# A change to a kernel

A Trainium2 kernel in raw Bass. Each change is traced through the code before it is run; then its result is given, and at the end why.

## The inputs

The reference program's inputs, by name, type and shape:

~~~text
x: float32 [16, 128, 256]
ctx_512: float32 [16, 128, 128]
itok_BxS2xS_0_7: int32 [16, 128, 128]
L0_attn_Wq: float32 [256, 256]
L0_attn_bq: float32 [256]
L0_attn_Wk: float32 [256, 256]
L0_attn_bk: float32 [256]
L0_attn_Wv: float32 [256, 256]
L0_attn_bv: float32 [256]
L0_attn_Wo: float32 [256, 256]
L0_attn_bo: float32 [256]
L0_xattn_proj_in: float32 [8, 512, 256]
L0_xattn_proj_out: float32 [8, 256, 512]
L0_ffn_weight: float32 [256, 256]
~~~

## The kernel

This version passes the check below. Parts that the changes do not touch are left out, as marked.

~~~python
from contextlib import ExitStack
import concourse.bass as bass
from concourse import mybir
ALU = mybir.AluOpType
ACT = mybir.ActivationFunctionType
AX_X = mybir.AxisListType.X
F32 = mybir.dt.float32
BF16 = mybir.dt.bfloat16
F16 = mybir.dt.float16
I32 = mybir.dt.int32
P = 128
BATCH, SEQ, D = 16, 128, 256
HEADS = 16
DH = D // HEADS
TOPK = 32
EXPERTS, HIDDEN = 8, 512
CD = D // P
CH = HIDDEN // P
UB = 2
UT = UB * SEQ
UNITS = BATCH // UB
HG = P // DH
GROUPS = HEADS // HG
TILES = UB * GROUPS
QB = P // HG
BLOCKS = SEQ // QB
FREE_BLOCKS = TOPK // QB
HALF = BLOCKS // 2
STRIP = 32
STRIPS = [slice(i, i + STRIP) for i in range(0, P, STRIP)]
SH = STRIP // DH
VW = DH + 1
SCALE = DH ** -0.5
EPS = 1e-5
MASKED = -1e30
TAKEN = -3e38
ROUND = 1.5 * 2.0 ** 23
QPOS, QNEG = 7, 8
RING_STEPS = 2 * EXPERTS
STAGED = 2
EXPONENT = 1 << 23
def keys(j):
    return QB * (j + 1)
def pitch(half):
    return QB * (HALF * (half + 1) - 1)
def score_at(j):
    half, i = divmod(j, HALF)
    return (HI_FROM if half else 0) + pitch(half) * i
def prob_at(j):
    return 64 * j if j < HALF else 64 * HALF + P * (j - HALF)
P_COLS = prob_at(BLOCKS)
SEL_FROM = prob_at(FREE_BLOCKS)
HI_FROM = pitch(0) * (HALF - 1) + keys(HALF - 1)
S_COLS = HI_FROM + pitch(1) * (HALF - 1) + keys(BLOCKS - 1)
LO_FROM = 512 - HI_FROM
ROUNDS = TOPK // 8
STAGES = 2 * ROUNDS - 1
SEL_GROUP = (BLOCKS - FREE_BLOCKS) // 2
SEL_STEPS = 2 * STAGES
def expert_steps():
    steps = [("L1", 0, 0), ("L1", 0, 1)]
    for e in range(1, EXPERTS):
        steps += [("L1", e, 0), ("L2", e - 1, 0), ("L1", e, 1), ("L2", e - 1, 1)]
    return steps + [("L2", EXPERTS - 1, 0), ("L2", EXPERTS - 1, 1)]
SLOTS = 4 * EXPERTS
STEADY = {
# ... lines 67 to 77 left out
FIRST = STEADY | {
# ... lines 79 to 87 left out
SECOND = STEADY | {
# ... lines 89 to 96 left out
LAST = STEADY | {
# ... lines 98 to 105 left out
PREP_SLOTS = 6.0
PREP = {
# ... lines 108 to 110 left out
TILE_STEPS = (("pe", "scores"), ("act", "copy_scores"), ("act", "exp"), ("dve", "keep"), ("pe", "attend"),
              ("dve", "normalise"))
UNIT_STEPS = (
# ... lines 114 to 122 left out
PREP_STEPS = (("sp", "load_w"), ("act", "w_squares"), ("pe", "w_sum"), ("dve", "w_scale"), ("act", "w_high"),
              ("pool", "w1_low"), ("pool", "w2_low"))
def build_schedule():
    placed = []
    def put(slot, engine, name, v, *args):
        placed.append((slot, (engine, name, v, args)))
    for v in range(UNITS):
        at = FIRST if v == 0 else SECOND if v == 1 else LAST if v == UNITS - 1 else STEADY
        base = SLOTS * v
        for i, (kind, e, z) in enumerate(expert_steps()):
            s = base + at["experts"] + i
            put(s, "pe", kind, v, e, z)
            if kind == "L1":
                put(s + at["relu"], "act", "relu", v, e, z)
                put(s + at["h_low"], "pool", "h_low", v, e, z)
            elif z == 1:
                put(s + at["gate_out"], "act", "gate_out", v, e)
                put(s + at["gated_add"], "pool", "gated_add", v, e)
        for k in range(TILES):
            tile = base + SLOTS // TILES * k + at[f"shift{k}"]
            put(tile, "dve", "first_max", v, k)
            for r in range(STAGES):
                put(tile + at["select"] + r // 2 * at["pace"], "dve", "select", v, k, r)
            for engine, name in TILE_STEPS:
                put(tile + at[name], engine, name, v, k)
            for half, n in enumerate(("", "2")):
                put(tile + at["turn_probs" + n], "pe", "turn_probs", v, k, half)
                put(tile + at["copy_probs" + n], "act", "copy_probs", v, k, half)
            put(base + at["spread_q"] + k, "pool", "spread_q", v, k)
        for b in range(UB):
            put(base + at["gate_sums"] + b, "dve", "gate_sums", v, b)
        for engine, name in UNIT_STEPS:
            put(base + at[name], engine, name, v)
    for e in range(EXPERTS):
        for engine, name in PREP_STEPS:
# ... lines 158 to 161 left out
    for engine, name in (("act", "ffn_abs"), ("pe", "ffn_sum"), ("dve", "ffn_ternary")):
        put(PREP[name], engine, name, 0)
    return [step for _, step in sorted(placed, key=lambda x: x[0])]
SCHEDULE = build_schedule()
def decoder_layer(nc, x, xt, ctx_w, itok, wqt, bq, wkt, bk, wvt, bv, wot, bo, w1t, w2t, ffnt,
                  c_ident, c_hadamard, c_causal, c_heads, out):
    with ExitStack() as stack:
        def sb(name, shape, dt=F32):
            return stack.enter_context(nc.sbuf_tensor(name, shape, dt))
        def sem(name):
            return stack.enter_context(nc.semaphore(name))
        def bank(name):
            return stack.enter_context(nc.psum_tensor(name, [P, 512], F32))
# ... lines 175 to 193 left out
        ident_h = sb("ident_h", [P, P], BF16)
        causal = sb("causal", [P, HALF * QB])
        causal_h = sb("causal_h", [P, HALF * QB], BF16)
        head_mask = sb("head_mask", [P, SH])
        ones = sb("ones", [P, P])
        minus_half = sb("minus_half", [P, UB])
        xt_sb = sb("xt_sb", [P, CD, UT])
        qt_sb = sb("qt_sb", [P, GROUPS, UT])
        kt_sb = sb("kt_sb", [P, GROUPS, UT])
        q_spread = sb("q_spread", [P, TILES, BLOCKS, SH, QB])
        v_sb = sb("v_sb", [P, UB * HEADS, VW])
        s_sb = sb("s_sb", [P, 2, S_COLS])
# ... lines 206 to 209 left out
        p_sb = sb("p_sb", [P, 2, P_COLS])
        pt_sb = sb("pt_sb", [P, 2, HG, BLOCKS, QB])
        rsum = sb("rsum", [P, HG])
        o_sb = sb("o_sb", [P, UB, D])
# ... lines 214 to 245 left out
        ps_s = stack.enter_context(nc.psum_tensor("ps_s", [P, 1024], F32))
        ps_e = ps_s[:, 1024 - (P_COLS - SEL_FROM):1024]
        ps_pt, ps_misc = bank("ps_pt"), bank("ps_misc")
        ps_z = [bank("ps_z0"), bank("ps_z1")]
# ... lines 250 to 284 left out
        MISC = {
# ... lines 286 to 292 left out
        def walk(engine, step, eng):
            for e, name, v, args in SCHEDULE:
                if e == engine:
                    step(name, v, *args)
        def wait(eng, s, value):
            if value > 0:
                eng.wait_ge(s, value)
# ... lines 300 to 302 left out
            def rows(a):
                return a.rearrange("(c p) n -> p c n", p=P)
            def load_xt(v):
                for read in (q_ready, k_ready, v_ready):
                    wait(sp, read, v)
                sp.dma_start(xt_sb[:, :, :], rows(xt)[:, :, v * UT:(v + 1) * UT]).then_inc(s_xt, 16)
# ... lines 309 to 346 left out
        CONSTS = 5 * 16
        @block.gpsimd
        def _(pool):
            nc.gpsimd.memset(minus_half[:, :], -0.5)
            nc.gpsimd.memset(ones[:, :], 1.0)
            nc.gpsimd.memset(v_sb[:, :, DH:VW], 1.0)
            nc.gpsimd.memset(pt_sb[:, :, :, :, :], 0.0).then_inc(pool_const, 1)
            pool.wait_ge(s_const, CONSTS)
            def step(name, v, *args):
                if name == "spread_q":
# ... lines 357 to 361 left out
                    nc.gpsimd.tensor_tensor(
                        q_spread[:, k, :, :, :], q_in.broadcast_to([P, BLOCKS, SH, QB]),
                        head_mask[:, :].rearrange("p (a h c) -> p a h c", a=1, c=1).broadcast_to([P, BLOCKS, SH, QB]),
                        ALU.mult).then_inc(spread_ready, 1)
                elif name == "x_plus_bo":
# ... lines 367 to 390 left out
                    nc.gpsimd.tensor_tensor(lo[:, e, :, :], raw[:, e % STAGED, :, :], hi[:, e, :, :],
                                            ALU.subtract).then_inc(ready, 1)
                elif name == "gated_add":
                    e, = args
                    pool.wait_ge(go_done, EXPERTS * v + e + 1)
                    prev = x1 if e == 0 else acc
                    wait(pool, acc_done, EXPERTS * v + e)
                    if e == 0:
                        wait(pool, x2_ready, v)
                    nc.gpsimd.tensor_tensor(acc[:, :, :], go_sb[:, e % 2, :, :], prev[:, :, :], ALU.add)\
                        .then_inc(acc_done, 1)
                elif name == "ffn_residual":
                    pool.wait_ge(f_scaled, v + 1)
                    wait(pool, out_ready, v)
                    nc.gpsimd.tensor_tensor(t3[:, :, :], f_sb[:, :, :], x2[:, :, :], ALU.add).then_inc(t3_ready, 1)
                elif name in ("rstd1", "rstd2", "rstd3"):
                    i = int(name[-1]) - 1
                    pool.wait_ge(stat_step[i], 2 * (v + 1))
                    pool.sem_inc(pool_held, 1)
                    nc.gpsimd.tensor_scalar(var_eps[:, i, :], meanvar[:, i, :, 1], EPS, None, ALU.add)\
                        .then_inc(eps_added[i], 1)
                    pool.wait_ge(eps_added[i], v + 1)
                    nc.gpsimd.tensor_tensor(rstd[:, i, :], var_eps[:, i, :], minus_half[:, :], ALU.pow)\
                        .then_inc(rstd_ready[i], 1)
            walk("pool", step, pool)
        @block.scalar
        def _(act):
            act.wait_ge(s_const, CONSTS)
            act.activation(ident_h[:, :], ident[:, :], ACT.Copy)
            act.activation(causal_h[:, :], causal[:, :], ACT.Copy).then_inc(cast_done, 1)
            def step(name, v, *args):
                n = TILES * v + args[0] if name in ("exp", "copy_scores", "copy_probs") else None
                if name == "copy_q" or name == "copy_k":
                    ready, dst, bias, copied = ((q_ready, qt_sb, bq_sb, q_copied) if name == "copy_q"
                                                else (k_ready, kt_sb, bk_sb, k_copied))
                    act.wait_ge(ready, v + 1)
                    if name == "copy_q":
                        wait(act, spread_ready, TILES * v)
                    else:
                        wait(act, s_ready, TILES * v)
                    for g in range(GROUPS):
                        last = act.activation(dst[:, g, :], ps_misc[:, g * UT:(g + 1) * UT], ACT.Identity,
                                              bias=bias[:, g:g + 1])
                    last.then_inc(copied, 1)
                elif name == "copy_v":
                    act.wait_ge(v_ready, v + 1)
                    wait(act, pv_ready, TILES * v)
                    act.activation(v_sb[:, :, 0:DH], ps_misc[:, :].rearrange("p (h d) -> p h d", d=DH), ACT.Copy)\
                        .then_inc(v_copied, 1)
                elif name == "copy_scores":
                    k, = args
                    wait(act, p_ready, n - 1)
                    act.wait_ge(s_ready, n + 1)
                    act.activation(s_sb[:, k % 2, :], ps_s[:, LO_FROM:LO_FROM + S_COLS], ACT.Copy).then_inc(s_copied, 1)
                elif name == "exp":
                    k, = args
                    act.wait_ge(max_ready, n + 1)
                    act.sem_inc(act_held, 1)
                    act.activation(neg_max[:, k % 2, :], top8[:, k % 2, :, 0], ACT.Copy, scale=-SCALE)\
                        .then_inc(nmax_ready, 1)
                    act.wait_ge(nmax_ready, n + 1)
                    wait(act, pt_ready, 2 * n - 2)
                    if n < TILES * UNITS - 1:
                        act.wait_ge(s_copied, n + 2)
                    for j in range(BLOCKS):
                        m, at = QB * (j + 1), prob_at(j)
                        dst = p_sb[:, k % 2, at:at + m] if j < FREE_BLOCKS else ps_e[:, at - SEL_FROM:at - SEL_FROM + m]
                        last = act.activation(dst, s_sb[:, k % 2, score_at(j):score_at(j) + m], ACT.Exp,
                                              bias=neg_max[:, k % 2, j:j + 1], scale=SCALE)
                    last.then_inc(e_ready, 1)
                elif name == "copy_probs":
                    k, half = args
                    rows = P if half else P // 2
                    act.wait_ge(pt_ready, 2 * n + half + 1)
                    wait(act, pv_ready, n - 1)
                    act.activation(
                        pt_sb[0:rows, k % 2, :, HALF * half:HALF * (half + 1), :].rearrange("p h j q -> p j h q"),
                        ps_pt[0:rows, :].rearrange("p (j h q) -> p j h q", h=HG, q=QB), ACT.Copy)\
                        .then_inc(pt_copied, 1)
                elif name == "copy_ot":
                    act.wait_ge(ot_ready, v + 1)
                    if v == 0:
                        act.wait_ge(s_vo, 64)
                    for c in range(CD):
                        last = act.activation(ot_sb[:, c, :], ps_misc[:, c * UT:(c + 1) * UT], ACT.Identity,
                                              bias=bv_sb[:, c:c + 1])
                    last.then_inc(ot_copied, 1)
                elif name in ("x1t_high", "x2t_high"):
                    ready, dst, done = ((x1t_ready, x1t_hi, x1t_high) if name == "x1t_high"
                                        else (x2t_ready, x2t_hi, x2t_high))
                    act.wait_ge(ready, v + 1)
                    act.activation(dst[:, :, :], ps_misc[:, :].rearrange("p (c t) -> p c t", c=CD), ACT.Copy)\
                        .then_inc(done, 1)
                elif name == "relu":
                    e, z = args
                    i = RING_STEPS * v + 2 * e + z
                    act.wait_ge(l1_done, i + 1)
                    wait(act, l2_done, RING_STEPS * v + 2 * e - 2)
                    act.activation(h_hi[:, e % 2, 2 * z:2 * z + 2, :],
                                   ps_z[z][:, :].rearrange("p (c t) -> p c t", c=2), ACT.Relu)\
                        .then_inc(relu_done, 1)
                    wait(act, h_low_done, i - 1)
                    act.activation(h_raw[:, z, :, :],
                                   ps_z[z][:, :].rearrange("p (c t) -> p c t", c=2), ACT.Relu)\
                        .then_inc(relu_done, 1)
                elif name == "gate_out":
                    e, = args
                    act.wait_ge(l2_done, RING_STEPS * v + 2 * e + 2)
                    if e == 0:
                        act.wait_ge(gate_ready, v + 1)
                    wait(act, acc_done, EXPERTS * v + e - 1)
                    for b in range(UB):
                        last = act.activation(go_sb[:, e % 2, b, :], ps_o[e % 2][:, b * D:(b + 1) * D], ACT.Copy,
                                              scale=gate[:, b, e:e + 1])
                    last.then_inc(go_done, 1)
                elif name == "ffn_abs":
                    act.wait_ge(s_ffnw, 32)
                    act.activation(tmp_a[:, :, :], ffn_sb[:, :, :], ACT.Abs).then_inc(ffn_abs, 1)
                    act.activation(had_h[:, :, :], had_sb[:, :, :], ACT.Copy).then_inc(had_cast, 1)
                elif name == "w_squares":
                    e, = args
                    act.wait_ge(w_loaded[e % STAGED], 32 * (e // STAGED + 1))
                    act.activation(w1_hi[:, e, :, :], w1_raw[:, e % STAGED, :, :], ACT.Square,
                                   accum_out=w_sq[:, e, 0:1])
                    act.activation(w2_hi[:, e, :, :], w2_raw[:, e % STAGED, :, :], ACT.Square,
                                   accum_out=w_sq[:, e, 1:2]).then_inc(w_squared, 1)
                elif name == "w_high":
                    e, = args
                    act.wait_ge(w_step, 3 * (e + 1))
                    act.activation(w1_hi[:, e, :, :], w1_raw[:, e % STAGED, :, :], ACT.Copy,
                                   scale=w_pow[:, e, 0:1]).then_inc(w_high_ready, 1)
                    act.activation(w2_hi[:, e, :, :], w2_raw[:, e % STAGED, :, :], ACT.Copy,
                                   scale=w_pow[:, e, 1:2]).then_inc(w_high_ready, 1)
                elif name == "to_q4":
                    act.wait_ge(quant_step, 4 * (v + 1))
                    act.activation(q4[:, :, :], clipped[:, :, :], ACT.Copy, bias=-ROUND).then_inc(q4_ready, 1)
                elif name == "copy_q4t":
                    act.wait_ge(q4t_ready, v + 1)
                    act.activation(q4t[:, :, :], misc_h[:, 0:CD * UT].rearrange("p (c t) -> p c t", c=CD), ACT.Copy)\
                        .then_inc(q4t_copied, 1)
            walk("act", step, act)
        @block.tensor
        def _(pe):
            misc_before = [None]
            def take_misc(name, v, k=0):
                if misc_before[0] is not None:
                    s, per_unit, count, v0, k0 = misc_before[0]
                    pe.wait_ge(s, v0 * per_unit + count(k0))
                misc_before[0] = (*MISC[name], v, k)
            def project(w, ready):
                for g in range(GROUPS):
                    for c in range(CD):
                        last = pe.matmul(ps_misc[:, g * UT:(g + 1) * UT], w[:, c, g * P:(g + 1) * P],
                                         xt_sb[:, c, :], start=c == 0, stop=c == CD - 1)
                last.then_inc(ready, 1)
            def rows_by(lhs_parts, rhs, ready):
                terms = [(lhs, c) for c in range(CD) for lhs in lhs_parts]
                for b in range(UB):
                    for n, (lhs, c) in enumerate(terms):
                        last = pe.matmul(ps_misc[:, b * D:(b + 1) * D], lhs[:, c, b * SEQ:(b + 1) * SEQ],
                                         rhs[:, c, :], start=n == 0, stop=n == len(terms) - 1)
                last.then_inc(ready, 1)
            def turn(src, idn, ready, dst):
                for c in range(CD):
                    for b in range(UB):
                        last = pe.transpose(dst[:, c * UT + b * SEQ:c * UT + (b + 1) * SEQ],
                                            src[:, b, c * P:(c + 1) * P], idn[:, :])
                last.then_inc(ready, 1)
            def step(name, v, *args):
                if name in MISC:
                    take_misc(name, v, *args)
                if name == "q":
                    pe.wait_ge(s_xt, 16 * (v + 1))
                    project(wq_sb, q_ready)
                elif name == "k":
                    pe.wait_ge(s_xt, 16 * (v + 1))
                    project(wk_sb, k_ready)
                elif name == "v":
                    pe.wait_ge(s_xt, 16 * (v + 1))
                    if v == 0:
                        pe.wait_ge(s_vo, 64)
                    rows_by([xt_sb], wv_sb, v_ready)
                elif name == "ffn_sum":
                    pe.wait_ge(pool_const, 1)
                    pe.wait_ge(ffn_abs, 1)
                    for c in range(CD):
                        last = pe.matmul(ps_o[1][:, 0:D], ones[:, :], tmp_a[:, c, :], start=c == 0, stop=c == CD - 1)
                    last.then_inc(ffn_sum, 1)
                elif name == "scores":
                    k, = args
                    n = TILES * v + k
                    b, g = divmod(k, GROUPS)
                    if n == 0:
                        pe.wait_ge(cast_done, 1)
                    pe.wait_ge(spread_ready, n + 1)
                    pe.wait_ge(k_copied, v + 1)
                    wait(pe, p_ready, n - 1)
                    wait(pe, s_copied, n)
                    wait(pe, s_zeroed, 1)
                    pe.sem_inc(pe_held, 1)
                    for half in range(2):
                        for i in range(HALF):
                            j = HALF * half + i
                            to = LO_FROM + score_at(j)
                            for at in STRIPS:
                                pe.matmul(ps_s[at, to:to + keys(j)],
                                          q_spread[at, k, j, :, :].rearrange("p h q -> p (h q)"),
                                          kt_sb[at, g, b * SEQ:b * SEQ + keys(j)], start=i == 0, stop=True,
                                          skip_group_check=True)
                    for half in range(2):
                        to, step_by = LO_FROM + score_at(HALF * half) + keys(HALF * half), pitch(half) + QB
                        for at in STRIPS:
                            own = ps_s[at, to - step_by:to + (HALF - 1) * step_by].rearrange("p (i c) -> p i c", i=HALF)
                            last = pe.matmul(own[:, :, step_by - QB:step_by], ident_h[at, at],
                                             causal_h[at, :].rearrange("p (i c) -> p i c", i=HALF),
                                             start=False, stop=True, skip_group_check=True)
                    last.then_inc(s_ready, 1)
                elif name == "turn_probs":
                    k, half = args
                    n = TILES * v + k
                    pe.wait_ge(p_ready, n + 1)
                    wait(pe, pt_copied, 2 * n + half)
                    for i in range(HALF):
                        at = prob_at(HALF * half + i)
                        last = pe.transpose(ps_pt[:, i * P:(i + 1) * P], p_sb[:, k % 2, at:at + P], ident[:, :])
                    last.then_inc(pt_ready, 1)
                elif name == "attend":
                    k, = args
                    n = TILES * v + k
                    b, g = divmod(k, GROUPS)
                    pe.wait_ge(pt_copied, 2 * n + 2)
                    pe.wait_ge(v_copied, v + 1)
                    for h in range(HG):
                        for half in range(2):
                            rows = slice(HALF * QB * half, HALF * QB * (half + 1))
                            last = pe.matmul(ps_misc[rows, h * VW:(h + 1) * VW],
                                             pt_sb[:, k % 2, h, HALF * half:HALF * (half + 1), :]
                                             .rearrange("p j q -> p (j q)"),
                                             v_sb[:, b * HEADS + g * HG + h, :], start=True, stop=True)
                    last.then_inc(pv_ready, 1)
                elif name == "turn_o":
                    pe.wait_ge(o_ready, TILES * (v + 1))
                    turn(o_sb, ident, ot_ready, ps_misc)
                elif name == "out_proj":
                    pe.wait_ge(ot_copied, v + 1)
                    rows_by([ot_sb], wo_sb, y_ready)
                elif name == "turn_x1":
                    pe.wait_ge(x1_ready, v + 1)
                    turn(x1, ident, x1t_ready, ps_misc)
                elif name == "L1":
                    e, z = args
                    i = RING_STEPS * v + 2 * e + z
                    if e == 0 and z == 0:
                        pe.wait_ge(x1t_low, v + 1)
                    if v == 0:
                        pe.wait_ge(w1_low_ready, e + 1)
                    wait(pe, relu_done, 2 * i - 2)
                    for d in range(2):
                        at = (2 * z + d) * P
                        terms = [(w, x, c) for c in range(CD) for w, x in ((w1_lo, x1t_hi), (w1_hi, x1t_lo),
                                                                           (w1_hi, x1t_hi))]
                        for n, (w, x, c) in enumerate(terms):
                            last = pe.matmul(ps_z[z][:, d * UT:(d + 1) * UT], w[:, e, c, at:at + P], x[:, c, :],
                                             start=n == 0, stop=n == len(terms) - 1)
                    last.then_inc(l1_done, 1)
                elif name == "L2":
                    e, b = args
                    i = RING_STEPS * v + 2 * e + b
                    if v == 0:
                        pe.wait_ge(w2_low_ready, e + 1)
                    pe.wait_ge(h_low_done, RING_STEPS * v + 2 * e + 2)
                    wait(pe, go_done, EXPERTS * v + e - 1)
                    if v == 0 and e == 0:
                        pe.wait_ge(w_step, 3 * EXPERTS - 2)
                        pe.wait_ge(ffn_prep, 1)
                    terms = [(h, w, c) for c in range(CH) for h, w in ((h_lo, w2_hi), (h_hi, w2_lo), (h_hi, w2_hi))]
                    for n, (h, w, c) in enumerate(terms):
                        last = pe.matmul(ps_o[e % 2][:, b * D:(b + 1) * D],
                                         h[:, e % 2, c, b * SEQ:(b + 1) * SEQ], w[:, e, c, :],
                                         start=n == 0, stop=n == len(terms) - 1)
                    last.then_inc(l2_done, 1)
                elif name == "w_sum":
                    e, = args
                    if e == 0:
                        pe.wait_ge(pool_const, 1)
                    pe.wait_ge(w_squared, e + 1)
                    wait(pe, w_step, 3 * e - 2)
                    pe.matmul(ps_o[0][:, 0:2], ones[:, :], w_sq[:, e, :], start=True, stop=True)\
                        .then_inc(w_summed, 1)
                elif name == "turn_x2":
                    pe.wait_ge(x2_ready, v + 1)
                    turn(x2, ident, x2t_ready, ps_misc)
                elif name == "hadamard":
                    pe.wait_ge(x2t_low, v + 1)
                    pe.wait_ge(had_cast, 1)
                    rows_by([x2t_lo, x2t_hi], had_h, xh_ready)
                elif name == "turn_q4":
                    pe.wait_ge(q4_ready, v + 1)
                    turn(q4, ident_h, q4t_ready, misc_h)
                elif name == "ffn":
                    pe.wait_ge(q4t_copied, v + 1)
                    pe.wait_ge(ffn_prep, 3)
                    rows_by([q4t], tern_sb, f_ready)
            pe.wait_ge(s_qk, 32)
            walk("pe", step, pe)
        @block.vector
        def _(dve):
            V = nc.vector
            def layernorm_stats(i, src, v):
                for b in range(UB):
                    last = V.bn_stats(stats[:, i, b, :], src[:, b, :])
                last.then_inc(stat_step[i], 1)
                dve.wait_ge(stat_step[i], 2 * v + 1)
                dve.sem_inc(dve_held, 1)
                for b in range(UB):
                    last = V.bn_aggr(meanvar[:, i, b, :], stats[:, i, b, :])
                last.then_inc(stat_step[i], 1)
            def layernorm_apply(i, dst, src, v, ready):
                dve.wait_ge(rstd_ready[i], v + 1)
                dve.sem_inc(dve_held, 1)
                for b in range(UB):
                    last = V.tensor_scalar(dst[:, b, :], src[:, b, :], meanvar[:, i, b, 0:1], rstd[:, i, b:b + 1],
                                           ALU.subtract, ALU.mult)
                last.then_inc(ready, 1)
            def step(name, v, *args):
                if name == "first_max":
                    k, = args
                    n = TILES * v + k
                    dve.wait_ge(s_copied, n + 1)
                    wait(dve, e_ready, n - 1)
                    dve.sem_inc(dve_held, 1)
                    for j in range(BLOCKS):
                        last = V.max(top8[:, k % 2, j, :],
                                     s_sb[:, k % 2, score_at(j):score_at(j) + QB * (j + 1)])
                    last.then_inc(max_ready, 1)
                elif name == "select":
                    k, r = args
                    n = TILES * v + k
                    if r == 0:
                        dve.wait_ge(max_ready, n + 1)
                        wait(dve, p_ready, n)
                    for i, j in enumerate(range(FREE_BLOCKS, BLOCKS)):
                        m = QB * (j + 1)
                        t = taken[:, prob_at(j):prob_at(j) + m]
                        if r > 0 and i % SEL_GROUP == 0:
                            dve.wait_ge(sel_step, SEL_STEPS * n + 2 * (r - 1) + i // SEL_GROUP + 1)
                        if i % SEL_GROUP == 0:
                            dve.sem_inc(dve_held, 1)
                        if r % 2 == 1:
                            last = V.max(next8[:, j, :], t)
                        elif r == 0:
                            last = V.match_replace(t, top8[:, k % 2, j, :],
                                                   s_sb[:, k % 2, score_at(j):score_at(j) + m], TAKEN)
                        else:
                            last = V.match_replace(t, next8[:, j, :], t, TAKEN)
                        if i % SEL_GROUP == SEL_GROUP - 1:
                            last.then_inc(sel_step, 1)
                elif name == "keep":
                    k, = args
                    n = TILES * v + k
                    dve.wait_ge(e_ready, n + 1)
                    dve.wait_ge(sel_step, SEL_STEPS * (n + 1))
                    wait(dve, pt_ready, 2 * n - 2)
                    V.scalar_tensor_tensor(p_sb[:, k % 2, SEL_FROM:P_COLS], taken[:, SEL_FROM:P_COLS], TAKEN, ps_e,
                                           ALU.is_equal, ALU.mult).then_inc(p_ready, 1)
                elif name == "normalise":
                    k, = args
                    n = TILES * v + k
                    b, g = divmod(k, GROUPS)
                    dve.wait_ge(pv_ready, n + 1)
                    wait(dve, ot_ready, v)
                    pv = ps_misc[:, 0:HG * VW].rearrange("p (h c) -> p h c", c=VW)
                    V.reciprocal(rsum[:, :], pv[:, :, DH]).then_inc(rsum_ready, 1)
                    dve.wait_ge(rsum_ready, n + 1)
                    V.tensor_tensor(o_sb[:, b, g * P:(g + 1) * P].rearrange("p (h c) -> p h c", c=DH),
                                    pv[:, :, 0:DH],
                                    rsum[:, :].rearrange("p (h a) -> p h a", a=1).broadcast_to([P, HG, DH]),
                                    ALU.mult).then_inc(o_ready, 1)
                elif name == "ln1_stats":
                    dve.wait_ge(y_ready, v + 1)
                    dve.wait_ge(xb_ready, v + 1)
                    wait(dve, x1_ready, v)
                    V.tensor_tensor(t1[:, :, :], ps_misc[:, :].rearrange("p (b n) -> p b n", b=UB),
                                    xb_sb[:, :, :], ALU.add).then_inc(t1_ready, 1)
                    dve.wait_ge(t1_ready, v + 1)
                    layernorm_stats(0, t1, v)
                elif name == "ln1_apply":
                    wait(dve, x1t_ready, v)
                    wait(dve, acc_done, EXPERTS * (v - 1) + 1)
                    layernorm_apply(0, x1, t1, v, x1_ready)
                elif name == "gate_sums":
                    b, = args
                    dve.wait_ge(s_ctx, 32 * (v + 1))
                    for e in range(EXPERTS):
                        last = V.scalar_tensor_tensor(gate_part[:, b, e, :], itok_sb[:, b, :], float(e),
                                                      ctx_sb[:, b, :], ALU.is_equal, ALU.mult,
                                                      accum_out=gate_raw[:, b, e:e + 1])
                    last.then_inc(gate_summed, 1)
                elif name == "gate_scale":
                    dve.wait_ge(gate_summed, UB * (v + 1))
                    dve.wait_ge(w_undo_step, 2)
                    wait(dve, go_done, EXPERTS * v)
                    undo = w_undo[:, :].rearrange("p (b e) -> p b e", b=1).broadcast_to([P, UB, EXPERTS])
                    V.tensor_tensor(gate[:, :, :], gate_raw[:, :, :], undo, ALU.mult).then_inc(gate_ready, 1)
                elif name in ("x1t_low", "x2t_low"):
                    high, hi, lo, done = ((x1t_high, x1t_hi, x1t_lo, x1t_low) if name == "x1t_low"
                                          else (x2t_high, x2t_hi, x2t_lo, x2t_low))
                    dve.wait_ge(high, v + 1)
                    V.tensor_tensor(lo[:, :, :], ps_misc[:, :].rearrange("p (c t) -> p c t", c=CD), hi[:, :, :],
                                    ALU.subtract).then_inc(done, 1)
                elif name == "ffn_ternary":
                    dve.wait_ge(ffn_sum, 1)
                    V.tensor_scalar(wscale[:, :], ps_o[1][:, 0:D], 1.0 / D, 1e-5, ALU.mult, ALU.max)\
                        .then_inc(ffn_prep, 1)
                    dve.wait_ge(ffn_prep, 1)
                    for c in range(CD):
                        V.scalar_tensor_tensor(tmp_a[:, c, :], wscale[:, :], 0.5, ffn_sb[:, c, :], ALU.mult,
                                               ALU.is_lt)
                        last = V.scalar_tensor_tensor(tmp_b[:, c, :], wscale[:, :], -0.5, ffn_sb[:, c, :], ALU.mult,
                                                      ALU.is_gt)
                    last.then_inc(ffn_prep, 1)
                    dve.wait_ge(ffn_prep, 2)
                    V.tensor_tensor(tern_sb[:, :, :], tmp_a[:, :, :], tmp_b[:, :, :], ALU.subtract)\
                        .then_inc(ffn_prep, 1)
                elif name == "w_scale":
                    e, = args
                    dve.wait_ge(w_summed, e + 1)
                    V.tensor_scalar(w_ms[:, e, :], ps_o[0][:, 0:2], 1.0 / (HIDDEN * D), 1e-36, ALU.mult, ALU.max)\
                        .then_inc(w_step, 1)
                    dve.wait_ge(w_step, 3 * e + 1)
                    V.tensor_scalar(w_half[:, e, :], w_ms[:, e, :].bitcast(I32), 24, None, ALU.logical_shift_right)\
                        .then_inc(w_step, 1)
                    dve.wait_ge(w_step, 3 * e + 2)
                    V.tensor_scalar(w_pow[:, e, :].bitcast(I32), w_half[:, e, :], -float(EXPONENT),
                                    190.0 * EXPONENT, ALU.mult, ALU.add).then_inc(w_step, 1)
                    if e == EXPERTS - 1:
                        dve.wait_ge(w_step, 3 * EXPERTS)
# ... lines 828 to 867 left out
                elif name == "ln3_apply":
                    dve.wait_ge(s_store, 16 * (v + 1))
                    layernorm_apply(2, out_sb, t3, v, out_ready)
            V.memset(ps_s[:, :], 0.0).then_inc(s_zeroed, 1)
            for b in (taken, p_sb):
                last = V.memset(b[:], 0.0)
# ... lines 874 to 876 left out
_INPUTS = ["x", "xt", "ctx_w", "itok", "wqt", "bq", "wkt", "bk", "wvt", "bv", "wot", "bo", "w1t", "w2t", "ffnt",
           "c_ident", "c_hadamard", "c_causal", "c_heads"]
def kernel(x, ctx_512, itok_BxS2xS_0_7, L0_attn_Wq, L0_attn_bq, L0_attn_Wk, L0_attn_bk, L0_attn_Wv, L0_attn_bv,
# ... lines 880 to 887 left out
    def by_chunk(bias):
        return np.asarray(bias).reshape(CD, P).T
    row, col = np.arange(P)[:, None], np.arange(P)[None, :]
    arrays = {
# ... lines 892 to 901 left out
        "c_causal": np.tile(np.where(col[:, :QB] > row % QB, MASKED, 0.0), (1, HALF)).astype(np.float32),
        "c_heads": (row // DH % SH == col[:, :SH]).astype(np.float32),
    }
    arrays = {f"in_{n}": np.ascontiguousarray(arrays[n]) for n in _INPUTS}
    nc = bacc.Bacc("TRN2", target_bir_lowering=False, num_devices=1)
    args = [nc.dram_tensor(n, a.shape, mb.dt.from_np(a.dtype), kind="ExternalInput").ap() for n, a in arrays.items()]
    out = nc.dram_tensor("out", (BATCH, SEQ, D), mb.dt.float32, kind="ExternalOutput").ap()
# ... lines 909 to 912 left out
~~~

## The check

Each version is built for the chip and then run in the instruction-level simulator with its race detector on. The run must end, and the outputs must be finite and agree with the reference within bounds. A version can fail by a data race, a semaphore race, a deadlock, NaN or inf, wrong values, a read of memory that it has not written, or a refusal by the build. The simulator fills memory that was never written with NaN and refuses most reads of bytes that still belong to an earlier tile. The race detector takes semaphore waits and drains, with what follows from them, as order. Queue order serves between TensorE's matmuls and transposes, except in the row-tile case below; on another engine it does not order a compute instruction's write after an earlier compute instruction's read, whatever the distance. It also counts as data races, when nothing orders them, two engines on one PSUM bank and 32-partition quadrant, reads included; two matmuls from different row tiles of one tiling mode into one bank and quadrant; and two Pool instructions in which different Q7 cores both read or both write the same 16 partitions, the cores being counted from each operand's start partition. A wait on an engine's compute instruction covers its earlier compute instructions. Most reads of SBUF or PSUM bytes last written under another tensor's name are refused, padding included.

## Change 1, to the kernel above

~~~diff
--- before.py
+++ after.py
@@ -588,12 +588,12 @@
                     wait(pe, s_copied, n)
                     wait(pe, s_zeroed, 1)
                     pe.sem_inc(pe_held, 1)
-                    for half in range(2):
-                        for i in range(HALF):
+                    for i in range(HALF):
+                        for half in range(2):
                             j = HALF * half + i
                             to = LO_FROM + score_at(j)
-                            for at in STRIPS:
-                                pe.matmul(ps_s[at, to:to + keys(j)],
+                            for s, at in enumerate(STRIPS):
+                                pe.matmul(ps_s[STRIPS[s ^ half], to:to + keys(j)],
                                           q_spread[at, k, j, :, :].rearrange("p h q -> p (h q)"),
                                           kt_sb[at, g, b * SEQ:b * SEQ + keys(j)], start=i == 0, stop=True,
                                           skip_group_check=True)
@@ -624,7 +624,7 @@
                         for half in range(2):
                             rows = slice(HALF * QB * half, HALF * QB * (half + 1))
                             last = pe.matmul(ps_misc[rows, h * VW:(h + 1) * VW],
-                                             pt_sb[:, k % 2, h, HALF * half:HALF * (half + 1), :]
+                                             pt_sb[:, k % 2, h ^ SH * half, HALF * half:HALF * (half + 1), :]
                                              .rearrange("p j q -> p (j q)"),
                                              v_sb[:, b * HEADS + g * HG + h, :], start=True, stop=True)
                     last.then_inc(pv_ready, 1)
~~~

### Trace

1. Hunk 1 (`scores`): the `half` and `i` loops swap nesting. The output partitions become `STRIPS[s ^ half]`, while the operands `q_spread[at, ...]` and `kt_sb[at, ...]` keep strip `s`. It touches `ps_s` (two banks). Hunk 2 (`attend`): the head index of `pt_sb` becomes `h ^ SH * half`. No semaphore changes.

2. Constants. HG = 128/16 = 8, QB = 16, BLOCKS = 8, HALF = 4, SH = 2. pitch(0) = 48 and pitch(1) = 112. HI_FROM = 144 + 64 = 208, S_COLS = 208 + 336 + 128 = 672, LO_FROM = 304. Half 0 covers columns 304..511, which is the first bank. Half 1 covers 512..975, which is the second bank.

3. Does the loop swap break `start=i == 0`? The first trips are (i=0, half 0, j=0) at 304..319 and (i=0, half 1, j=4) at 512..591. Each half lies in its own bank, and each quadrant of a bank gets exactly one starting matmul, issued before i = 1, 2, 3 there. A middle trip, i=2, half 1, j=6, goes to 512+224 = 736..847 without start. The bits at its columns are clear, so it overwrites. The last trip, j=7, goes to 848..975. The accumulation flags hold under the new nesting.

4. Which heads land where? The 32 output rows of one matmul are (h q) of the heads in strip s: heads 2s and 2s+1. With half 1, s=0 writes partitions 32..63, s=1 writes 0..31, s=2 writes 96..127 and s=3 writes 64..95. So for j >= 4 the row position h holds head h^2.

5. Does hunk 2 undo that? `*` binds before `^`, so the index is h ^ (2*half). For h=0, half 1 it reads position 2, which holds head 0; for h=5 it reads position 7, which holds head 5; for h=7 it reads 5, which holds head 7. All indices stay in 0..7, and `copy_probs` fills every h position for both halves (`p j h q`). In between, max, select, exp and `keep` act row by row, and the causal values depend only on `row % QB`, so the permutation passes through. Values agree.

6. Are the new operands legal? The contraction is 32 rows from partition 32s, and the output is 32 partitions from 32(s^1): tile (32s, 32(s^1)). The Trainium skill lets row tile and column tile be chosen independently at 0/32/64/96, so an off-diagonal tile is allowed.

7. Which row tiles now share a bank and quadrant? Among the half 1 score matmuls, quadrant s^1 of the second bank is written only by row tile s, for every i. Half 0 keeps row tile s on quadrant s of the first bank. Within the score loops each bank and quadrant has one row tile.

8. Do the mask matmuls follow? They are unchanged: `own = ps_s[at, ...]` with `ident_h[at, at]` and `causal_h[at, :]`, so row tile s writes quadrant s in both halves. For half 1, `to` = 304+208+80 = 592 and the step is 128, so `own` spans 464..975. Its last 16 columns of each 128 are 576..591, 704..719, 832..847 and 960..975. These are inside the score ranges of j = 4..7.

9. Take quadrant 0 of the second bank. For j=7 the score matmul into it is s=1, reading partitions 32..63, hence row tile 32, writing columns 848..975. The mask matmul into it reads partitions 0..31, hence row tile 0, and adds at 960..975. Both use 32-row, 32-column tiles: the same tiling mode, different row tiles, one bank and quadrant, overlapping bytes.

10. Does anything order them? Between the score loops and the mask loop there is no `wait_ge`; the only increment is `last.then_inc(s_ready, 1)` after the final mask matmul. The four half 0 mask matmuls that lie between are on the same queue and add no wait. The skill on PSUM says different row tiles may not access one bank at the same time and leaves the synchronization to software. The check, too, denies queue order across row tiles. The pair stays unordered, on the first tile n=0 and on all later ones.

11. Remaining places. The next tile's scores wait on `s_copied` >= n, whose ACT copy waited on `s_ready`, so the pairs across tiles are ordered. `attend` contracts all 128 partitions in both halves and only a `pt_sb` index moved; `pt_copied` >= 2n+2 covers both copies.

12. The permutation is consistent and the flags hold, but the half 1 mask matmuls sit on other row tiles than the scores they add to. The clash is fixed by the program, with no wait between. The forecast is a data race in the second bank of `ps_s` at the first `scores` step.

Verdict before the run: it fails with a data race (chance of passing: 5 in 100).

### Result

The version failed with a data race.

~~~text
PsumBankConflict: PSUM bank conflict (core 0): PE WRITE(ps_s) and the earlier PE WRITE(ps_s) both use PSUM bank 1, partitions 0-31, and nothing orders them: the earlier instruction is PE instruction #38 and engine PE is only synchronized with PE instructions through #8. PSUM collision: two Tensor Engine matmuls from different row tiles (stationary operands at SBUF partitions 32 and 0, tiling mode 32x32) write the same PSUM bank quadrant (partitions 0-31 and 0-31) without ordering. The PE array runs different row tiles of one tiling mode concurrently; on trn2 this is NRT error 1004 (PSUM_COLLISION) at 4 or more fp32 columns per matmul and silently wrong sums at 1-2 columns.
Prior Instruction I-2995 :  PE Matmult out=[dt.float32@ps_s_set+848:[[1024, 32], [1, 128]]] in=[dt.float32@kt_sb_set+16384:[[512, 32], [1, 128]], dt.float32@q_spread_set+32992:[[1024, 32], [1, 32]]] start_tensor_calc=False stop_tensor_calc=True tile_size=(32, 32) tile_position=(32, 0) 
Current Instruction I-3002 :  PE Matmult out=[dt.float32@ps_s_set+576:[[1024, 32], [128, 4], [1, 16]]] in=[dt.bfloat16@causal_h_set:[[64, 32], [1, 64]], dt.bfloat16@ident_h_set:[[128, 32], [1, 32]]] start_tensor_calc=False stop_tensor_calc=True tile_size=(32, 32) tile_position=(0, 0) 
~~~

## Trying a fix

Steps 9 and 10 found this: bank 1, partitions 0-31, score matmul #38 from row tile 32 (columns 848 on), mask matmul from row tile 0 (columns 576 on). The repair gives each mask matmul its scores' row tile, so `own` takes `STRIPS[s ^ half]`.

~~~diff
--- before.py
+++ after.py
@@ -600,6 +600,7 @@
                     for half in range(2):
                         to, step_by = LO_FROM + score_at(HALF * half) + keys(HALF * half), pitch(half) + QB
-                        for at in STRIPS:
-                            own = ps_s[at, to - step_by:to + (HALF - 1) * step_by].rearrange("p (i c) -> p i c", i=HALF)
+                        for s, at in enumerate(STRIPS):
+                            own = ps_s[STRIPS[s ^ half], to - step_by:to + (HALF - 1) * step_by]\
+                                .rearrange("p (i c) -> p i c", i=HALF)
                             last = pe.matmul(own[:, :, step_by - QB:step_by], ident_h[at, at],
                                              causal_h[at, :].rearrange("p (i c) -> p i c", i=HALF),
~~~

In bank 1, row tile s now writes only quadrant s^1, for scores and mask alike; queue order serves within one row tile. `ident_h[at, at]` stays a 32x32 identity, and `causal_h` repeats every 16 rows, so moving it to the neighbouring quadrant keeps the values. Counts and waits are unchanged. The remaining risk is a hidden slip in the permuted heads, which `h ^ SH * half` appears to undo correctly. Chance of passing: 94 in 100.

The patched version passed the check.

The pass confirms that the moved `own` leaves each quadrant of the second bank with one row tile within a `scores` step, and that the values agree; the patched version was not run on a chip. It cures the fault, adds no wait, and keeps the swapped loops, the off-diagonal tiles and `h ^ SH * half`. Hunk 2 is tested only together with the rest.

## Why change 1 failed

The rule is in the Trainium skill's PSUM page: two matmuls from different row tiles of one tiling mode may not write one bank and quadrant at once, and software must order them. Before the change strip `at` served operands and output alike, so each quadrant had one row tile and queue order was enough. For a chip, the message speaks of error 1004; whether these two, with six matmuls between them in the queue, overlap there is not shown.

The trace in hindsight. The forecast was right, and steps 9 and 10 decided it. Recounted: `own` spans 592-128 = 464 to 592+384 = 976, and its mask runs start at 576, 704, 832 and 960, as step 8 has it. The pass of the patched version bears out steps 3, 5 and 6 in the simulator.

To carry over. When matmul outputs are moved to other PSUM partitions while their operands stay, list for each bank and quadrant the row tile of every matmul that writes there, whether it overwrites or accumulates and whichever columns it takes. Where two of them come from different row tiles of one tiling mode, queue order does not serve: they need a wait or an explicit drain between them, one common row tile, or different banks or quadrants.
